# One-layer attention plus Kronecker-MLP kernel: constant set-up moved between engines, and the separators between waits and instructions reworked

A Trainium2 kernel in raw Bass, reviewed for correctness before it was run.

## The reference

~~~python
import numpy as np
import jax
import jax.numpy as jnp
def _softmax(x, axis=-1):
    return jax.nn.softmax(x, axis=axis)
def _gelu(x):
    return jax.nn.gelu(x, approximate=True)
def _silu(x):
    return jax.nn.silu(x)
def _sigmoid(x):
    return jax.nn.sigmoid(x)
def _layernorm(x, axis=-1, eps=1e-5):
    m = jnp.mean(x, axis=axis, keepdims=True)
    v = jnp.var(x, axis=axis, keepdims=True)
    return (x - m) / jnp.sqrt(v + eps)
def _scatter_add(tgt, idx, src, axis=0):
    return tgt.at[idx].add(src)
def _segment_sum(src, seg, n):
    return jax.ops.segment_sum(src, seg, n)
kernel_name = 'mk_metaformer_d1_conv_nhwc384_1a5eb8'
def setup_inputs(seed: int = 0):
    np.random.seed(seed)
    _w = jnp.asarray
    def _rec_inputs():
        import jax
        import jax.numpy as jnp
        _gk = jax.random.key(seed)
        x = -0.0005963 + 1.001 * jax.random.normal(jax.random.fold_in(_gk, 1), (8, 32, 32, 384), jnp.float32)
        return x
    x = _rec_inputs()
    def _L0_conv_setup():
        import jax, jax.numpy as jnp
        import numpy as np
        B, H, W, DIM = (8, 32, 32, 384)
        HEAD_DIM = 32
        NUM_HEADS = DIM // HEAD_DIM
        ATTN_DIM = NUM_HEADS * HEAD_DIM
        GP_NUM = 20
        key = jax.random.key(seed)
        k1, k2, k3, k4 = jax.random.split(key, 4)
        x = jax.random.normal(k1, (B, H, W, DIM), dtype=jnp.float32)
        W_qkv = jax.random.normal(k2, (DIM, 3 * ATTN_DIM), dtype=jnp.float32) * DIM ** (-0.5)
        gp_w = jax.random.normal(k3, (GP_NUM, DIM), dtype=jnp.float32) * DIM ** (-0.5)
        t_param = jnp.ones((1,), dtype=jnp.float32)
        W_proj = jax.random.normal(k4, (ATTN_DIM, DIM), dtype=jnp.float32) * ATTN_DIM ** (-0.5)
        return {'x': x, 'W_qkv': W_qkv, 'gp_w': gp_w, 't_param': t_param, 'W_proj': W_proj}
    _L0_conv_all = _L0_conv_setup()
    _L0_conv_in = {k: v for k, v in _L0_conv_all.items() if k in ('W_qkv', 'gp_w', 't_param', 'W_proj', )}
    del _L0_conv_all
    def _L0_ffn_setup():
        import jax, jax.numpy as jnp
        import numpy as np
        D_MODEL = 384
        D_FF = 1536
        key = jax.random.key(seed)
        k_x, k1, k2, k3, k4 = jax.random.split(key, 5)
        std = 0.02
        return {'x': jax.random.normal(k_x, (16, 2048, D_MODEL), dtype=jnp.float32), 'c_fc_1': std * jax.random.normal(k1, (1536, 32), dtype=jnp.float32), 'c_fc_2': std * jax.random.normal(k2, (1, 12), dtype=jnp.float32), 'c_proj_1': std * jax.random.normal(k3, (32, 1536), dtype=jnp.float32), 'c_proj_2': std * jax.random.normal(k4, (12, 1), dtype=jnp.float32)}
    _L0_ffn_all = _L0_ffn_setup()
    _L0_ffn_in = {k: v for k, v in _L0_ffn_all.items() if k in ('c_fc_1', 'c_fc_2', 'c_proj_1', 'c_proj_2', )}
    del _L0_ffn_all
    return {
        "x": x,
        "L0_conv_W_qkv": _L0_conv_in["W_qkv"],
        "L0_conv_gp_w": _L0_conv_in["gp_w"],
        "L0_conv_t_param": _L0_conv_in["t_param"],
        "L0_conv_W_proj": _L0_conv_in["W_proj"],
        "L0_ffn_c_fc_1": _L0_ffn_in["c_fc_1"],
        "L0_ffn_c_fc_2": _L0_ffn_in["c_fc_2"],
        "L0_ffn_c_proj_1": _L0_ffn_in["c_proj_1"],
        "L0_ffn_c_proj_2": _L0_ffn_in["c_proj_2"],
    }
def reference(x, L0_conv_W_qkv, L0_conv_gp_w, L0_conv_t_param, L0_conv_W_proj, L0_ffn_c_fc_1, L0_ffn_c_fc_2, L0_ffn_c_proj_1, L0_ffn_c_proj_2):
    import jax
    import jax.numpy as jnp
    def _L0_conv_ref(x, W_qkv, gp_w, t_param, W_proj):
        import jax, jax.numpy as jnp
        import numpy as np
        B, H, W, DIM = (8, 32, 32, 384)
        HEAD_DIM = 32
        NUM_HEADS = DIM // HEAD_DIM
        ATTN_DIM = NUM_HEADS * HEAD_DIM
        GP_NUM = 20
        b, h, w, c = x.shape
        n = h * w
        scale = HEAD_DIM ** (-0.5)
        qkv = x.reshape(b, n, c) @ W_qkv
        q, k, v = jnp.split(qkv, 3, axis=-1)
        q = q.reshape(b, n, NUM_HEADS, HEAD_DIM).transpose(0, 2, 1, 3)
        k = k.reshape(b, n, NUM_HEADS, HEAD_DIM).transpose(0, 2, 1, 3)
        v = v.reshape(b, n, NUM_HEADS, HEAD_DIM).transpose(0, 2, 1, 3)
        attn = jax.nn.softmax(jnp.einsum('bhnd,bhmd->bhnm', q, k) * scale, axis=-1)
        gp = gp_w.reshape(NUM_HEADS, GP_NUM, HEAD_DIM)
        t = jax.nn.softplus(t_param)[0]
        gw = jax.nn.softmax(jnp.einsum('bhnd,hmd->bhnm', q, gp) / t, axis=-1)
        group_weight = jnp.einsum('bhnm,bhkm->bhnk', gw, gw)
        attn = attn * group_weight
        attn = attn / (attn.sum(axis=2, keepdims=True) + 1e-08)
        out = jnp.einsum('bhnm,bhmd->bhnd', attn, v)
        out = out.transpose(0, 2, 1, 3).reshape(b, h, w, ATTN_DIM)
        return out @ W_proj
    def _L0_ffn_ref(x, c_fc_1, c_fc_2, c_proj_1, c_proj_2):
        import jax, jax.numpy as jnp
        import numpy as np
        D_MODEL = 384
        D_FF = 1536
        w_fc = jnp.kron(c_fc_1, c_fc_2)
        w_proj = jnp.kron(c_proj_1, c_proj_2)
        h = x @ w_fc.T
        h = jax.nn.gelu(h, approximate=False)
        out = h @ w_proj.T
        return out
    def _gn(v, G=32, eps=1e-5):
        B_, H_, W_, C_ = v.shape
        g = v.reshape(B_, H_, W_, G, C_ // G)
        m = jnp.mean(g, axis=(1, 2, 4), keepdims=True)
        s = jnp.var(g, axis=(1, 2, 4), keepdims=True)
        return ((g - m) / jnp.sqrt(s + eps)).reshape(v.shape)
    def _ln_c(v, eps=1e-6):
        m = jnp.mean(v, axis=-1, keepdims=True)
        s = jnp.var(v, axis=-1, keepdims=True)
        return (v - m) / jnp.sqrt(s + eps)
    def _ln_t(v, eps=1e-5):
        m = jnp.mean(v, axis=-1, keepdims=True)
        s = jnp.var(v, axis=-1, keepdims=True)
        return (v - m) / jnp.sqrt(s + eps)
    def _to_tokens(v):
        B_, H_, W_, C_ = v.shape
        return v.reshape(B_, H_ * W_, C_)
    def _from_tokens(t, like):
        return t.reshape(like.shape)
    x = x + _L0_conv_ref(_ln_c(x), L0_conv_W_qkv, L0_conv_gp_w, L0_conv_t_param, L0_conv_W_proj)
    t = _to_tokens(x)
    t = t + _L0_ffn_ref(_ln_t(t), L0_ffn_c_fc_1, L0_ffn_c_fc_2, L0_ffn_c_proj_1, L0_ffn_c_proj_2)
    x = _from_tokens(t, x)
    return x
_drawn_inputs = setup_inputs
def setup_inputs(seed=0):
    import zlib
    import numpy as np
    out = dict(_drawn_inputs(seed))
    spreads = {}
    factors = {'L0_conv_gp_w': 8.0,
     'L0_ffn_c_fc_1': 8.0,
     'L0_ffn_c_fc_2': 8.0,
     'L0_ffn_c_proj_1': 8.0,
     'L0_ffn_c_proj_2': 8.0}
    for name, (base, spread) in spreads.items():
        noise = np.random.default_rng([zlib.crc32(name.encode()), seed]).standard_normal(out[name].shape)
        drawn = base * np.exp(spread * noise) if base else spread * noise
        out[name] = jnp.asarray(drawn.astype(out[name].dtype))
    for name, factor in factors.items():
        out[name] = (out[name] * factor).astype(out[name].dtype)
    return out
~~~

## The kernel before

This version failed with a data race:

~~~text
RaceCondition: Serialization hazard (Pool instruction with Q7 core 6 writing SBUF partitions 96-111 then Pool instruction with Q7 core 0 writing SBUF partitions 96-111): the earlier instruction is Pool instruction #7 and engine Pool is only synchronized with Pool instructions through #4 when the current instruction issues; two Q7 cores both reading, or both writing, the same 16 SBUF partitions at the same time can corrupt data and hang the Pool engine (seen on trn2 hardware). Make the Pool engine wait for the earlier instruction's completion before it issues the current one.
Earlier instruction:
I-407 :  PL Memset out=[dt.float32@gw_set:[[1024, 128], [1, 1024]]] mode=Const constant=0  update:S[const_ok]++1
Current instruction:
I-408 :  PL Memset out=[dt.float32@k_st_set+393216:[[4096, 2], [1, 4096]]] mode=Const constant=1065353216  update:S[const_ok]++1
~~~

~~~python
from contextlib import ExitStack
import concourse.bass as bass
from concourse import mybir
F32 = mybir.dt.float32
F32R = mybir.dt.float32r
ALU = mybir.AluOpType
ACT = mybir.ActivationFunctionType
X = mybir.AxisListType.X
P = 128
BATCH, TOK, DIM = 8, 1024, 384
HEAD_DIM, GP_NUM, FF = 32, 20, 1536
HEADS = DIM // HEAD_DIM
HG = P // HEAD_DIM
GROUPS = HEADS // HG
KC = DIM // P
TT = TOK // P
CH = 512
NC = TOK // CH
KRON = 32
KIN = DIM // KRON
FB = FF // P
NT = HG * TT
SCALE = float(HEAD_DIM) ** -0.5
SPLIT = 3 * HEAD_DIM
AUG = SPLIT + 2
PIECES = 3 * HG * 2
def metaformer_layer(nc, x, w_qkv, w_proj, gp_blocks, t_param, fc1, fc2, p1, p2, out):
    x_t = x.rearrange("b (t p) c -> b t p c", p=P)
    out_t = out.rearrange("b (t p) c -> b t p c", p=P)
    with ExitStack() as ctx:
        def sb(name, shape, dt=F32):
            return ctx.enter_context(nc.sbuf_tensor(name, shape, dt))
        def sem(name):
            return ctx.enter_context(nc.semaphore(name))
        wqkv = sb("wqkv", [P, KC, 3 * DIM])
        wproj = sb("wproj", [P, KC, DIM])
        gpb = sb("gpb", [P, GROUPS, HG * GP_NUM])
        fc1_s = sb("fc1_s", [P, FF], F32R)
        fc2_row = sb("fc2_row", [P, DIM])
        p1_s = sb("p1_s", [P, FB, KRON])
        p2_s = sb("p2_s", [P, DIM])
        ident = sb("ident", [P, P])
        tpar = sb("tpar", [P, 8])
        x_in = sb("x_in", [P, 4, DIM])
        xn_t = sb("xn_t", [P, KC, TOK])
        attn_t = sb("attn_t", [P, GROUPS, TOK])
        y = sb("y", [P, 4, DIM])
        yn = sb("yn", [P, 2, DIM])
        z = sb("z", [P, 4, KRON])
        z_hi = sb("z_hi", [KRON, CH], F32R)
        z_lo = sb("z_lo", [KRON, CH], F32R)
        z_s = sb("z_s", [P, CH], F32R)
        stats = sb("stats", [P, 2, 8])
        rstd = sb("rstd", [P, 2, 1])
        var = sb("var", [P, 2, 1])
        minus_half = sb("minus_half", [P, 1])
        mean = sb("mean", [P, 2, 1])
        q_f = sb("q_f", [P, TOK])
        k_f = sb("k_f", [P, TOK])
        hi = [sb(f"hi{i}", [P, TOK], F32R) for i in range(2)]
        lo = [sb(f"lo{i}", [P, TOK], F32R) for i in range(2)]
        v_s = sb("v_s", [P, TT, P])
        q_st = sb("q_st", [AUG, HG, TOK], F32R)
        k_st = sb("k_st", [AUG, HG, TOK], F32R)
        ga_st = sb("ga_st", [SPLIT, HG, TOK], F32R)
        gb_st = sb("gb_st", [SPLIT, HG, TOK], F32R)
        gw = sb("gw", [P, NT, HEAD_DIM])
        gw_f = q_f
        mlp_part = k_f[:, 0:CH]
        gmax = sb("gmax", [P, NT])
        gsum = sb("gsum", [P, NT])
        grec = sb("grec", [P, NT])
        neg_max = sb("neg_max", [P, NT])
        row_sum = sb("row_sum", [P, NT])
        log_sum = sb("log_sum", [P, NT])
        neg_lse = sb("neg_lse", [P, NT])
        lse_hi = sb("lse_hi", [NT, P], F32R)
        lse_lo = sb("lse_lo", [NT, P], F32R)
        attn = sb("attn", [P, 2 * HG, TOK])
        fc1_raw = attn[:, 0:2, :].rearrange("p a n -> p (a n)")[:, 0:FF]
        csum = sb("csum", [P, 2, HG, NC])
        crec = sb("crec", [P, 2, HG])
        vc = sb("vc", [P, 2, HG, HEAD_DIM])
        ps = ctx.enter_context(nc.psum_tensor("ps", [P, 8, CH], F32))
        def wide(slot):
            return ps[:, 2 * slot:2 * slot + 2, :].rearrange("p a n -> p (a n)")
        weights_in, t_in, ident_ok, const_ok = sem("weights_in"), sem("t_in"), sem("ident_ok"), sem("const_ok")
        t_neg, t_exp, t_act, t_dve, fc1_ok = sem("t_neg"), sem("t_exp"), sem("t_act"), sem("t_dve"), sem("fc1_ok")
        x_in_sem = [sem(f"x_loaded{i}") for i in range(4)]
        x_stat, xn_ok, xn_tp, xn_t_ok = sem("x_stat"), sem("xn_ok"), sem("xn_tp"), sem("xn_t_ok")
        q_mm, k_mm, v_mm = sem("q_mm"), sem("k_mm"), sem("v_mm")
        q_ev, k_ev, v_ev = sem("q_ev"), sem("k_ev"), sem("v_ev")
        split_hi, split_ok, stacked = sem("split_hi"), sem("split_ok"), sem("stacked")
        g_mm, g_shift, g_exp, g_rec, g_ok = sem("g_mm"), sem("g_shift"), sem("g_exp"), sem("g_rec"), sem("g_ok")
        g_tp, g_ev, g_split, g_stacked = sem("g_tp"), sem("g_ev"), sem("g_split"), sem("g_stacked")
        s_mm, s_max, s_exp, s_log = sem("s_mm"), sem("s_max"), sem("s_exp"), sem("s_log")
        lse_ok, lse_tp, lse_split, lse_in = sem("lse_ok"), sem("lse_tp"), sem("lse_split"), sem("lse_in")
        st_mm, st_exp, gg_mm, a_ok, c_ok, vc_ok = sem("st_mm"), sem("st_exp"), sem("gg_mm"), sem("a_ok"), sem("c_ok"), sem("vc_ok")
        av_mm, av_ev = sem("av_mm"), sem("av_ev")
        y_in = [sem(f"y_loaded{i}") for i in range(4)]
        pj_mm, y_ok, y_stat, yn_ok, yf_ok, z_ok = sem("pj_mm"), sem("y_ok"), sem("y_stat"), sem("yn_ok"), sem("yf_ok"), sem("z_ok")
        z_tp, zh_ok, zl_ok, z_in = sem("z_tp"), sem("zh_ok"), sem("zl_ok"), sem("z_in")
        h_mm, h_ok, p_mm, p_ev, e_mm, out_ok = sem("h_mm"), sem("h_ok"), sem("p_mm"), sem("p_ev"), sem("e_mm"), sem("out_ok")
        stored = [sem(f"stored{i}") for i in range(4)]
        dve_step, pool_step, rstd_ok = sem("dve_step"), sem("pool_step"), sem("rstd_ok")
        def immediate(engine):
            engine.wait_ge(const_ok, 2)
        block = ctx.enter_context(nc.Block())
        @block.sync
        def _(sp):
            sp.dma_start(tpar[:, 0:1], t_param).then_inc(t_in, 16)
            for dst, src in ((wqkv[:, :, :], w_qkv), (wproj[:, :, :], w_proj), (gpb[:, :, :], gp_blocks),
                             (fc1_raw[:, :], fc1), (fc2_row[:, :], fc2), (p1_s[:, :, :], p1), (p2_s[:, :], p2)):
                sp.dma_start(dst, src).then_inc(weights_in, 16)
            def stack(pair, dst, signal):
                for j in range(HG):
                    rows = slice(HEAD_DIM * j, HEAD_DIM * (j + 1))
                    for r, part in enumerate(pair):
                        sp.dma_start(dst[HEAD_DIM * r:HEAD_DIM * (r + 1), j, :].bitcast(F32),
                                     part[rows, :].bitcast(F32)).then_inc(signal, 16)
            with sp.Fori(0, BATCH) as b:
                for t in range(TT):
                    sp.wait_ge(xn_tp, b * TT + (t - 3 if t >= 4 else 0))
                    immediate(sp)
                    sp.dma_start(x_in[:, t % 4, :], x_t[b, t]).then_inc(x_in_sem[t % 4], 16)
                for g in range(GROUPS):
                    u = b * GROUPS + g
                    sp.wait_ge(split_ok, u * 2 + 2)
                    sp.wait_ge(av_mm, u * TT)
                    stack((hi[0], hi[0], lo[0]), q_st, stacked)
                    stack((hi[1], lo[1], hi[1]), k_st, stacked)
                    sp.wait_ge(g_split, u + 1)
                    stack((hi[0], hi[0], lo[0]), ga_st, g_stacked)
                    stack((hi[0], lo[0], hi[0]), gb_st, g_stacked)
                    sp.wait_ge(lse_split, u * 2 + 2)
                    for r, part in enumerate((lse_hi, lse_lo)):
                        sp.dma_start(q_st[SPLIT + r:SPLIT + r + 1, :, :].bitcast(F32).rearrange("o h (t n) -> o (h t) n", n=P),
                                     part[:, :].bitcast(F32)).then_inc(lse_in, 16)
                for c in range(NC):
                    for i in range(4):
                        t = 4 * c + i
                        sp.wait_ge(stored[i], 16 * (b * NC + c))
                        immediate(sp)
                        sp.dma_start(y[:, i, :], x_t[b, t]).then_inc(y_in[i], 16)
                    sp.wait_ge(zh_ok, b * NC + c + 1)
                    sp.wait_ge(zl_ok, b * NC + c + 1)
                    for r, part in enumerate((z_hi, z_lo, z_hi, z_lo)):
                        sp.dma_start(z_s[KRON * r:KRON * (r + 1), :].bitcast(F32), part[:, :].bitcast(F32)).then_inc(z_in, 16)
                    for i in range(4):
                        sp.wait_ge(out_ok, b * TT + 4 * c + i + 1)
                        immediate(sp)
                        sp.dma_start(out_t[b, 4 * c + i], y[:, i, :]).then_inc(stored[i], 16)
            for i in range(4):
                sp.wait_ge(stored[i], 16 * BATCH * NC)
        @block.gpsimd
        def _(pool):
            pool.memset(ident[:, :], 0.0).then_inc(pool_step, 1)
            pool.memset(minus_half[:, :], -0.5).then_inc(pool_step, 1)
            pool.memset(gw[:, :, :], 0.0).then_inc(const_ok, 1)
            pool.memset(k_st[SPLIT:AUG, :, :].bitcast(F32), 1.0).then_inc(const_ok, 1)
            pool.wait_ge(pool_step, 2)
            pool.affine_select(out=ident[:, :], in_=ident[:, :], compare_op=ALU.not_equal, fill=1.0, base=0,
                               pattern=[[-1, P]], channel_multiplier=1).then_inc(ident_ok, 1)
            pool.wait_ge(weights_in, 16 * 7)
            pool.tensor_copy(fc1_s[:, :], fc1_raw[:, :]).then_inc(fc1_ok, 1)
            pool.wait_ge(fc1_ok, 1)
            pool.tensor_tensor(fc1_s[64:P, :], fc1_raw[64:P, :], fc1_s[64:P, :].bitcast(F32),
                               ALU.subtract).then_inc(fc1_ok, 1)
            with pool.Fori(0, BATCH) as b:
                for t in range(TT):
                    pool.wait_ge(x_stat, b * TT + t + 1)
                    pool.tensor_tensor(rstd[:, t % 2, :], var[:, t % 2, :], minus_half[:, :],
                                       ALU.pow).then_inc(rstd_ok, 1)
                    pool.wait_ge(rstd_ok, b * 2 * TT + t + 1)
                    immediate(pool)
                    pool.tensor_scalar(x_in[:, t % 4, :], x_in[:, t % 4, :], mean[:, t % 2, :], rstd[:, t % 2, :],
                                       ALU.subtract, ALU.mult).then_inc(xn_ok, 1)
                for g in range(GROUPS):
                    u = b * GROUPS + g
                    for i, (src, ready) in enumerate(((q_f, q_ev), (k_f, k_ev))):
                        pool.wait_ge(ready, u + 1)
                        pool.wait_ge(stacked, u * PIECES * 16)
                        pool.wait_ge(g_stacked, u * PIECES * 16)
                        immediate(pool)
                        pool.tensor_copy(hi[i][:, :], src[:, :]).then_inc(split_hi, 1)
                        pool.wait_ge(split_hi, u * 3 + i + 1)
                        pool.tensor_tensor(lo[i][:, :], src[:, :], hi[i][:, :].bitcast(F32),
                                           ALU.subtract).then_inc(split_ok, 1)
                    pool.wait_ge(g_rec, u + 1)
                    pool.tensor_tensor(gw[:, :, 0:GP_NUM], gw[:, :, 0:GP_NUM],
                                       grec[:, :].unsqueeze(2).broadcast_to([P, NT, GP_NUM]),
                                       ALU.mult).then_inc(g_ok, 1)
                    pool.wait_ge(g_ev, u + 1)
                    pool.wait_ge(stacked, (u + 1) * PIECES * 16)
                    immediate(pool)
                    pool.tensor_copy(hi[0][:, :], gw_f[:, :]).then_inc(split_hi, 1)
                    pool.wait_ge(split_hi, u * 3 + 3)
                    pool.tensor_tensor(lo[0][:, :], gw_f[:, :], hi[0][:, :].bitcast(F32),
                                       ALU.subtract).then_inc(g_split, 1)
                    for m in range(TT):
                        pool.wait_ge(c_ok, u * TT + m + 1)
                        pool.wait_ge(v_ev, u + 1)
                        if m >= 2:
                            pool.wait_ge(av_mm, u * TT + m - 1)
                        pool.tensor_tensor(vc[:, m % 2, :, :],
                                           v_s[:, m, :].rearrange("p (h d) -> p h d", h=HG),
                                           crec[:, m % 2, :].unsqueeze(2).broadcast_to([P, HG, HEAD_DIM]),
                                           ALU.mult).then_inc(vc_ok, 1)
                for t in range(TT):
                    pool.wait_ge(y_stat, b * TT + t + 1)
                    if t >= 2:
                        pool.wait_ge(z_ok, b * TT + t - 1)
                    pool.tensor_tensor(rstd[:, t % 2, :], var[:, t % 2, :], minus_half[:, :],
                                       ALU.pow).then_inc(rstd_ok, 1)
                    pool.wait_ge(rstd_ok, (2 * b + 1) * TT + t + 1)
                    immediate(pool)
                    pool.tensor_scalar(yn[:, t % 2, :], y[:, t % 4, :], mean[:, t % 2, :], rstd[:, t % 2, :],
                                       ALU.subtract, ALU.mult).then_inc(yn_ok, 1)
                    pool.wait_ge(yn_ok, b * TT + t + 1)
                    pool.tensor_tensor(yn[:, t % 2, :], yn[:, t % 2, :], fc2_row[:, :], ALU.mult).then_inc(yf_ok, 1)
        @block.scalar
        def _(act):
            act.wait_ge(t_dve, 1)
            act.activation(tpar[:, 2:3], tpar[:, 1:2], ACT.Exp).then_inc(t_exp, 1)
            act.wait_ge(t_exp, 1)
            act.activation(tpar[:, 3:4], tpar[:, 2:3], ACT.Ln, bias=1.0).then_inc(t_act, 1)
            with act.Fori(0, BATCH) as b:
                for t in range(TT):
                    act.wait_ge(xn_tp, b * TT + t + 1)
                    act.copy(xn_t[:, :, t * P:(t + 1) * P],
                             ps[:, t, 0:DIM].rearrange("p (k n) -> p k n", k=KC)).then_inc(xn_t_ok, 1)
                for g in range(GROUPS):
                    u = b * GROUPS + g
                    act.wait_ge(q_mm, u + 1)
                    act.wait_ge(g_split, u)
                    act.mul(q_f[:, :], wide(0), SCALE).then_inc(q_ev, 1)
                    act.wait_ge(k_mm, u + 1)
                    act.copy(k_f[:, :], wide(1)).then_inc(k_ev, 1)
                    act.wait_ge(v_mm, u + 1)
                    act.wait_ge(vc_ok, u * TT)
                    act.copy(v_s[:, :, :].rearrange("p t n -> p (t n)"), wide(2)).then_inc(v_ev, 1)
                    act.wait_ge(g_shift, u * 2 + 2)
                    act.wait_ge(t_dve, 4)
                    act.activation(gw[:, :, 0:GP_NUM], gw[:, :, 0:GP_NUM], ACT.Exp,
                                   scale=tpar[:, 6:7]).then_inc(g_exp, 1)
                    act.wait_ge(g_tp, u + 1)
                    act.wait_ge(split_ok, u * 2 + 2)
                    act.copy(gw_f[:, :], wide(0)).then_inc(g_ev, 1)
                    for i in range(NT):
                        act.wait_ge(s_max, u * NT + i + 1)
                        act.activation(wide(i % 4), wide(i % 4), ACT.Exp, bias=neg_max[:, i:i + 1],
                                       accum_out=row_sum[:, i:i + 1]).then_inc(s_exp, 1)
                    act.wait_ge(s_exp, (u + 1) * NT)
                    act.activation(log_sum[:, :], row_sum[:, :], ACT.Ln).then_inc(s_log, 1)
                    for i in range(NT):
                        act.wait_ge(st_mm, u * NT + i + 1)
                        if i >= 2 * HG:
                            act.wait_ge(av_mm, u * TT + i // HG - 1)
                        act.activation(attn[:, i % (2 * HG), :], wide(i % 2), ACT.Exp).then_inc(st_exp, 1)
                    act.wait_ge(av_mm, (u + 1) * TT)
                    act.copy(attn_t[:, g, :], wide(3)).then_inc(av_ev, 1)
                for c in range(NC):
                    bc = b * NC + c
                    act.wait_ge(z_tp, bc + 1)
                    act.wait_ge(z_in, 64 * bc)
                    act.copy(z_hi[:, :], ps[0:KRON, 4, :]).then_inc(zh_ok, 1)
                    for f in range(FB):
                        act.wait_ge(h_mm, bc * FB + f + 1)
                        if f >= 2 * HG:
                            act.wait_ge(p_mm, bc * KC + f // 4 - 1)
                        act.activation(attn[:, f % (2 * HG), 0:CH], ps[:, 5 + f % 2, :], ACT.Gelu).then_inc(h_ok, 1)
                    act.wait_ge(p_mm, (bc + 1) * KC)
                    act.copy(mlp_part[:, :], ps[:, 7, :]).then_inc(p_ev, 1)
        @block.tensor
        def _(pe):
            pe.wait_ge(ident_ok, 1)
            pe.wait_ge(const_ok, 2)
            pe.wait_ge(weights_in, 16 * 7)
            pe.wait_ge(fc1_ok, 2)
            with pe.Fori(0, BATCH) as b:
                pe.wait_ge(out_ok, b * TT)
                for t in range(TT):
                    pe.wait_ge(xn_ok, b * TT + t + 1)
                    for k in range(KC):
                        mm = pe.transpose(ps[:, t, k * P:(k + 1) * P], x_in[:, t % 4, k * P:(k + 1) * P], ident[:, :])
                    mm.then_inc(xn_tp, 1)
                pe.wait_ge(xn_t_ok, b * TT + TT)
                for g in range(GROUPS):
                    u = b * GROUPS + g
                    pe.wait_ge(av_ev, u)
                    for part, done in ((0, q_mm), (1, k_mm)):
                        cols = slice(part * DIM + g * P, part * DIM + (g + 1) * P)
                        for c in range(NC):
                            for k in range(KC):
                                mm = pe.matmul(ps[:, 2 * part + c, :], wqkv[:, k, cols],
                                               xn_t[:, k, c * CH:(c + 1) * CH], start=(k == 0), stop=(k == KC - 1))
                        mm.then_inc(done, 1)
                    for t in range(TT):
                        for k in range(KC):
                            mm = pe.matmul(ps[:, 4 + t // 4, (t % 4) * P:(t % 4 + 1) * P],
                                           xn_t[:, k, t * P:(t + 1) * P],
                                           wqkv[:, k, 2 * DIM + g * P:2 * DIM + (g + 1) * P],
                                           start=(k == 0), stop=(k == KC - 1))
                    mm.then_inc(v_mm, 1)
                    pe.wait_ge(q_ev, u + 1)
                    w = HG * GP_NUM
                    for t in range(TT):
                        mm = pe.matmul(ps[:, 6 + t // 4, (t % 4) * w:(t % 4 + 1) * w], q_f[:, t * P:(t + 1) * P],
                                       gpb[:, g, :], start=True, stop=True)
                    mm.then_inc(g_mm, 1)
                    pe.wait_ge(g_ok, u + 1)
                    for t in range(TT):
                        mm = pe.transpose(ps[:, t // 4, (t % 4) * P:(t % 4 + 1) * P],
                                          gw[:, HG * t:HG * (t + 1), :].rearrange("p h m -> p (h m)"), ident[:, :])
                    mm.then_inc(g_tp, 1)
                    pe.wait_ge(stacked, (u + 1) * PIECES * 16)
                    pe.wait_ge(g_ev, u + 1)
                    pe.wait_ge(k_ev, u + 1)
                    pe.wait_ge(v_ev, u + 1)
                    for i in range(NT):
                        h, t = i // TT, i % TT
                        if i >= 4:
                            pe.wait_ge(s_exp, u * NT + i - 3)
                        for c in range(NC):
                            mm = pe.matmul(ps[:, 2 * (i % 4) + c, :], q_st[0:SPLIT, h, t * P:(t + 1) * P],
                                           k_st[0:SPLIT, h, c * CH:(c + 1) * CH], start=True, stop=True)
                        mm.then_inc(s_mm, 1)
                    pe.wait_ge(lse_ok, u + 1)
                    pe.transpose(ps[0:NT, 0, 0:P], neg_lse[:, :], ident[:, :]).then_inc(lse_tp, 1)
                    pe.wait_ge(lse_in, (u + 1) * 32)
                    pe.wait_ge(g_stacked, (u + 1) * PIECES * 16)
                    def weigh_values(m):
                        pe.wait_ge(vc_ok, u * TT + m + 1)
                        for c in range(NC):
                            for h in range(HG):
                                mm = pe.matmul(ps[HEAD_DIM * h:HEAD_DIM * (h + 1), 6 + c, :], vc[:, m % 2, h, :],
                                               attn[:, HG * (m % 2) + h, c * CH:(c + 1) * CH],
                                               start=(m == 0), stop=(m == TT - 1))
                        mm.then_inc(av_mm, 1)
                    for i in range(NT):
                        m, h = i // HG, i % HG
                        if i >= 2:
                            pe.wait_ge(st_exp, u * NT + i - 1)
                        for c in range(NC):
                            mm = pe.matmul(ps[:, 2 * (i % 2) + c, :], k_st[:, h, m * P:(m + 1) * P],
                                           q_st[:, h, c * CH:(c + 1) * CH], start=True, stop=True)
                        mm.then_inc(st_mm, 1)
                        for c in range(NC):
                            if i >= 1:
                                pe.wait_ge(a_ok, u * 2 * NT + 2 * (i - 1) + c + 1)
                            pe.matmul(ps[:, 4 + c, :], ga_st[:, h, m * P:(m + 1) * P],
                                      gb_st[:, h, c * CH:(c + 1) * CH], start=True, stop=True).then_inc(gg_mm, 1)
                        if h == HG - 1 and m > 0:
                            weigh_values(m - 1)
                    weigh_values(TT - 1)
                pe.wait_ge(av_ev, (b + 1) * GROUPS)
                for c in range(NC):
                    bc = b * NC + c
                    pe.wait_ge(out_ok, bc * 4)
                    for i in range(4):
                        t = 4 * c + i
                        for k in range(KC):
                            mm = pe.matmul(ps[:, i, 0:DIM], attn_t[:, k, t * P:(t + 1) * P], wproj[:, k, :],
                                           start=(k == 0), stop=(k == KC - 1))
                        mm.then_inc(pj_mm, 1)
                    for i in range(4):
                        pe.wait_ge(z_ok, b * TT + 4 * c + i + 1)
                        mm = pe.transpose(ps[0:KRON, 4, i * P:(i + 1) * P], z[:, i, :], ident[:, :])
                    mm.then_inc(z_tp, 1)
                    pe.wait_ge(z_in, 64 * (bc + 1))
                    def mlp_out(r):
                        pe.wait_ge(h_ok, bc * FB + 4 * r + 4)
                        for j in range(4):
                            f = 4 * r + j
                            mm = pe.matmul(ps[KRON * j:KRON * (j + 1), 7, :], p1_s[:, f, :],
                                           attn[:, f % (2 * HG), 0:CH], start=(r == 0), stop=(r == FB // 4 - 1))
                        mm.then_inc(p_mm, 1)
                    for f in range(FB):
                        if f >= 2:
                            pe.wait_ge(h_ok, bc * FB + f - 1)
                        pe.matmul(ps[:, 5 + f % 2, :], fc1_s[:, f * P:(f + 1) * P], z_s[:, :],
                                  start=True, stop=True).then_inc(h_mm, 1)
                        if f % 4 == 1 and f > 4:
                            mlp_out(f // 4 - 1)
                    mlp_out(FB // 4 - 1)
                    pe.wait_ge(p_ev, bc + 1)
                    pe.wait_ge(y_ok, b * TT + 4 * c + 4)
                    for i in range(4):
                        pe.matmul(ps[:, i, 0:DIM], mlp_part[:, i * P:(i + 1) * P], p2_s[:, :],
                                  start=True, stop=True).then_inc(e_mm, 1)
        @block.vector
        def _(dve):
            dve.wait_ge(t_in, 16)
            dve.tensor_scalar(tpar[:, 7:8], tpar[:, 0:1], -1.0, None, ALU.mult).then_inc(t_neg, 1)
            dve.wait_ge(t_neg, 1)
            dve.tensor_tensor(tpar[:, 1:2], tpar[:, 0:1], tpar[:, 7:8], ALU.min).then_inc(t_dve, 1)
            dve.wait_ge(t_act, 1)
            dve.scalar_tensor_tensor(tpar[:, 4:5], tpar[:, 0:1], 0.0, tpar[:, 3:4], ALU.max, ALU.add).then_inc(t_dve, 1)
            dve.wait_ge(t_dve, 2)
            dve.tensor_scalar(tpar[:, 5:6], tpar[:, 4:5], SCALE, None, ALU.mult).then_inc(t_dve, 1)
            dve.wait_ge(t_dve, 3)
            dve.reciprocal(tpar[:, 6:7], tpar[:, 5:6]).then_inc(t_dve, 1)
            per_batch = 2 * TT * 3 + GROUPS * (3 + TT)
            with dve.Fori(0, BATCH) as b:
                steps = [0]
                def step(ins):
                    steps[0] += 1
                    ins.then_inc(dve_step, 1)
                    dve.wait_ge(dve_step, b * per_batch + steps[0])
                def layer_stats(src, t, eps, signal):
                    step(dve.bn_stats(stats[:, t % 2, 0:6], src))
                    immediate(dve)
                    step(dve.bn_aggr(stats[:, t % 2, 6:8], stats[:, t % 2, 0:6]))
                    step(dve.tensor_copy(mean[:, t % 2, :], stats[:, t % 2, 6:7]))
                    dve.tensor_scalar(var[:, t % 2, :], stats[:, t % 2, 7:8], eps, None, ALU.add).then_inc(signal, 1)
                for t in range(TT):
                    dve.wait_ge(x_in_sem[t % 4], 16 * (2 * b + t // 4 + 1))
                    if t >= 2:
                        dve.wait_ge(xn_ok, b * TT + t - 1)
                    layer_stats(x_in[:, t % 4, :], t, 1e-6, x_stat)
                for g in range(GROUPS):
                    u = b * GROUPS + g
                    dve.wait_ge(g_mm, u + 1)
                    dve.wait_ge(g_tp, u)
                    n = NT // 2
                    for i in range(2):
                        logits = ps[:, 6 + i, 0:n * GP_NUM].rearrange("p (a m) -> p a m", m=GP_NUM)
                        step(dve.tensor_reduce(gmax[:, n * i:n * (i + 1)], logits, X, ALU.max))
                        dve.tensor_tensor(gw[:, n * i:n * (i + 1), 0:GP_NUM], logits,
                                          gmax[:, n * i:n * (i + 1)].unsqueeze(2).broadcast_to([P, n, GP_NUM]),
                                          ALU.subtract).then_inc(g_shift, 1)
                    dve.wait_ge(g_exp, u + 1)
                    step(dve.tensor_reduce(gsum[:, :], gw[:, :, 0:GP_NUM], X, ALU.add))
                    dve.reciprocal(grec[:, :], gsum[:, :]).then_inc(g_rec, 1)
                    for i in range(NT):
                        dve.wait_ge(s_mm, u * NT + i + 1)
                        dve.tensor_reduce(neg_max[:, i:i + 1], wide(i % 4), X, ALU.max,
                                          negate=True).then_inc(s_max, 1)
                    dve.wait_ge(s_log, u + 1)
                    dve.tensor_tensor(neg_lse[:, :], neg_max[:, :], log_sum[:, :], ALU.subtract).then_inc(lse_ok, 1)
                    dve.wait_ge(lse_tp, u + 1)
                    dve.tensor_copy(lse_hi[:, :], ps[0:NT, 0, 0:P]).then_inc(lse_split, 1)
                    dve.wait_ge(lse_split, u * 2 + 1)
                    dve.tensor_tensor(lse_lo[:, :], ps[0:NT, 0, 0:P], lse_hi[:, :].bitcast(F32),
                                      ALU.subtract).then_inc(lse_split, 1)
                    for i in range(NT):
                        m, h = i // HG, i % HG
                        dve.wait_ge(st_exp, u * NT + i + 1)
                        for c in range(NC):
                            dve.wait_ge(gg_mm, u * 2 * NT + 2 * i + c + 1)
                            a = attn[:, i % (2 * HG), c * CH:(c + 1) * CH]
                            dve.tensor_tensor_reduce(a, ps[:, 4 + c, :], a, 1.0, 0.0, ALU.mult, ALU.add,
                                                     csum[:, m % 2, h, c:c + 1]).then_inc(a_ok, 1)
                        if h == HG - 1:
                            dve.wait_ge(a_ok, (u * NT + i + 1) * 2)
                            if m >= 2:
                                dve.wait_ge(vc_ok, u * TT + m - 1)
                            step(dve.scalar_tensor_tensor(crec[:, m % 2, :], csum[:, m % 2, :, 0], 1e-8,
                                                          csum[:, m % 2, :, 1], ALU.add, ALU.add))
                            dve.reciprocal(crec[:, m % 2, :], crec[:, m % 2, :]).then_inc(c_ok, 1)
                for c in range(NC):
                    bc = b * NC + c
                    for i in range(4):
                        t = 4 * c + i
                        dve.wait_ge(y_in[i], 16 * (bc + 1))
                        dve.wait_ge(pj_mm, b * TT + t + 1)
                        dve.tensor_tensor(y[:, i, :], ps[:, i, 0:DIM], y[:, i, :], ALU.add).then_inc(y_ok, 1)
                        dve.wait_ge(y_ok, b * TT + t + 1)
                        if t >= 2:
                            dve.wait_ge(yn_ok, b * TT + t - 1)
                        layer_stats(y[:, i, :], t, 1e-5, y_stat)
                        dve.wait_ge(yf_ok, b * TT + t + 1)
                        dve.tensor_reduce(z[:, i, :], yn[:, t % 2, :].rearrange("p (j l) -> p j l", l=KIN),
                                          X, ALU.add).then_inc(z_ok, 1)
                    dve.wait_ge(zh_ok, bc + 1)
                    dve.tensor_tensor(z_lo[:, :], ps[0:KRON, 4, :], z_hi[:, :].bitcast(F32),
                                      ALU.subtract).then_inc(zl_ok, 1)
                    for i in range(4):
                        dve.wait_ge(e_mm, b * TT + 4 * c + i + 1)
                        dve.tensor_tensor(y[:, i, :], ps[:, i, 0:DIM], y[:, i, :], ALU.add).then_inc(out_ok, 1)
                assert steps[0] == per_batch, steps
def kernel(x, L0_conv_W_qkv, L0_conv_gp_w, L0_conv_t_param, L0_conv_W_proj,
           L0_ffn_c_fc_1, L0_ffn_c_fc_2, L0_ffn_c_proj_1, L0_ffn_c_proj_2):
    import numpy as np
    import concourse.bacc as bacc
    from concourse.bass_utils import run_bass_kernel_spmd
    def rows(w):
        w = np.asarray(w)
        return np.ascontiguousarray(w.reshape(-1, P, w.shape[1]).transpose(1, 0, 2))
    gp = np.asarray(L0_conv_gp_w).reshape(GROUPS, HG, GP_NUM, HEAD_DIM)
    blocks = np.zeros((HG, HEAD_DIM, GROUPS, HG, GP_NUM), gp.dtype)
    for j in range(HG):
        blocks[j, :, :, j, :] = gp[:, j].transpose(2, 0, 1)
    spread = np.zeros((4, KRON, KRON, KIN), np.asarray(L0_ffn_c_proj_2).dtype)
    for j in range(KRON):
        spread[:, j, j, :] = np.asarray(L0_ffn_c_proj_2)[:, 0]
    arrays = {
        "x": np.ascontiguousarray(np.asarray(x).reshape(BATCH, TOK, DIM)),
        "w_qkv": rows(L0_conv_W_qkv),
        "w_proj": rows(L0_conv_W_proj),
        "gp_blocks": blocks.reshape(P, GROUPS, HG * GP_NUM),
        "t_param": np.ascontiguousarray(np.broadcast_to(np.asarray(L0_conv_t_param).reshape(1, 1), (P, 1))),
        "fc1": np.ascontiguousarray(np.tile(np.asarray(L0_ffn_c_fc_1).T, (4, 1))),
        "fc2": np.ascontiguousarray(np.broadcast_to(np.tile(np.asarray(L0_ffn_c_fc_2)[0], KRON), (P, DIM))),
        "p1": np.ascontiguousarray(np.asarray(L0_ffn_c_proj_1).reshape(KRON, FB, P).transpose(2, 1, 0)),
        "p2": spread.reshape(P, DIM),
    }
    nc = bacc.Bacc("TRN2", target_bir_lowering=False, num_devices=1)
    args = [nc.dram_tensor(name, a.shape, mybir.dt.from_np(a.dtype), kind="ExternalInput").ap()
            for name, a in arrays.items()]
    args.append(nc.dram_tensor("out", (BATCH, TOK, DIM), F32, kind="ExternalOutput").ap())
    metaformer_layer(nc, *args)
    r = run_bass_kernel_spmd(nc, [arrays], core_ids=[0])
    return r.results[0]["out"].reshape(np.asarray(x).shape)
~~~

## The change

The kernel runs layer norm, three groups of four attention heads with a grouped reweighting, the output projection and a factored MLP over eight batches, with hand-written semaphores between five engines. This version moves the fill of the two constant rows of `k_st` from the Pool engine to the Vector engine, so that Pool no longer runs a two-partition write next to a 128-partition one. It also makes Pool wait for the half-height `fc1_s` subtraction before the main loop. The old filler wait on `const_ok` becomes a `sem_inc` on a per-engine counter, so that the preceding wait stands as its own instruction.

~~~diff
--- before.py
+++ after.py
@@ -102,10 +102,11 @@
         z_tp, zh_ok, zl_ok, z_in = sem("z_tp"), sem("zh_ok"), sem("zl_ok"), sem("z_in")
         h_mm, h_ok, p_mm, p_ev, e_mm, out_ok = sem("h_mm"), sem("h_ok"), sem("p_mm"), sem("p_ev"), sem("e_mm"), sem("out_ok")
         stored = [sem(f"stored{i}") for i in range(4)]
         dve_step, pool_step, rstd_ok = sem("dve_step"), sem("pool_step"), sem("rstd_ok")
-        def immediate(engine):
-            engine.wait_ge(const_ok, 2)
+        passed = {"sp": sem("sp_passed"), "pool": sem("pool_passed"), "dve": sem("dve_passed")}
+        def stand_alone(engine, name):
+            engine.sem_inc(passed[name], 1)
         block = ctx.enter_context(nc.Block())
         @block.sync
         def _(sp):
             sp.dma_start(tpar[:, 0:1], t_param).then_inc(t_in, 16)
@@ -120,13 +121,14 @@
                                      part[rows, :].bitcast(F32)).then_inc(signal, 16)
             with sp.Fori(0, BATCH) as b:
                 for t in range(TT):
                     sp.wait_ge(xn_tp, b * TT + (t - 3 if t >= 4 else 0))
-                    immediate(sp)
+                    stand_alone(sp, "sp")
                     sp.dma_start(x_in[:, t % 4, :], x_t[b, t]).then_inc(x_in_sem[t % 4], 16)
                 for g in range(GROUPS):
                     u = b * GROUPS + g
                     sp.wait_ge(split_ok, u * 2 + 2)
+                    stand_alone(sp, "sp")
                     sp.wait_ge(av_mm, u * TT)
                     stack((hi[0], hi[0], lo[0]), q_st, stacked)
                     stack((hi[1], lo[1], hi[1]), k_st, stacked)
                     sp.wait_ge(g_split, u + 1)
@@ -139,50 +141,50 @@
                 for c in range(NC):
                     for i in range(4):
                         t = 4 * c + i
                         sp.wait_ge(stored[i], 16 * (b * NC + c))
-                        immediate(sp)
+                        stand_alone(sp, "sp")
                         sp.dma_start(y[:, i, :], x_t[b, t]).then_inc(y_in[i], 16)
                     sp.wait_ge(zh_ok, b * NC + c + 1)
                     sp.wait_ge(zl_ok, b * NC + c + 1)
                     for r, part in enumerate((z_hi, z_lo, z_hi, z_lo)):
                         sp.dma_start(z_s[KRON * r:KRON * (r + 1), :].bitcast(F32), part[:, :].bitcast(F32)).then_inc(z_in, 16)
                     for i in range(4):
                         sp.wait_ge(out_ok, b * TT + 4 * c + i + 1)
-                        immediate(sp)
+                        stand_alone(sp, "sp")
                         sp.dma_start(out_t[b, 4 * c + i], y[:, i, :]).then_inc(stored[i], 16)
             for i in range(4):
                 sp.wait_ge(stored[i], 16 * BATCH * NC)
         @block.gpsimd
         def _(pool):
             pool.memset(ident[:, :], 0.0).then_inc(pool_step, 1)
             pool.memset(minus_half[:, :], -0.5).then_inc(pool_step, 1)
             pool.memset(gw[:, :, :], 0.0).then_inc(const_ok, 1)
-            pool.memset(k_st[SPLIT:AUG, :, :].bitcast(F32), 1.0).then_inc(const_ok, 1)
             pool.wait_ge(pool_step, 2)
             pool.affine_select(out=ident[:, :], in_=ident[:, :], compare_op=ALU.not_equal, fill=1.0, base=0,
                                pattern=[[-1, P]], channel_multiplier=1).then_inc(ident_ok, 1)
             pool.wait_ge(weights_in, 16 * 7)
             pool.tensor_copy(fc1_s[:, :], fc1_raw[:, :]).then_inc(fc1_ok, 1)
             pool.wait_ge(fc1_ok, 1)
             pool.tensor_tensor(fc1_s[64:P, :], fc1_raw[64:P, :], fc1_s[64:P, :].bitcast(F32),
                                ALU.subtract).then_inc(fc1_ok, 1)
+            pool.wait_ge(fc1_ok, 2)
             with pool.Fori(0, BATCH) as b:
                 for t in range(TT):
                     pool.wait_ge(x_stat, b * TT + t + 1)
                     pool.tensor_tensor(rstd[:, t % 2, :], var[:, t % 2, :], minus_half[:, :],
                                        ALU.pow).then_inc(rstd_ok, 1)
                     pool.wait_ge(rstd_ok, b * 2 * TT + t + 1)
-                    immediate(pool)
+                    stand_alone(pool, "pool")
                     pool.tensor_scalar(x_in[:, t % 4, :], x_in[:, t % 4, :], mean[:, t % 2, :], rstd[:, t % 2, :],
                                        ALU.subtract, ALU.mult).then_inc(xn_ok, 1)
                 for g in range(GROUPS):
                     u = b * GROUPS + g
                     for i, (src, ready) in enumerate(((q_f, q_ev), (k_f, k_ev))):
                         pool.wait_ge(ready, u + 1)
                         pool.wait_ge(stacked, u * PIECES * 16)
                         pool.wait_ge(g_stacked, u * PIECES * 16)
-                        immediate(pool)
+                        stand_alone(pool, "pool")
                         pool.tensor_copy(hi[i][:, :], src[:, :]).then_inc(split_hi, 1)
                         pool.wait_ge(split_hi, u * 3 + i + 1)
                         pool.tensor_tensor(lo[i][:, :], src[:, :], hi[i][:, :].bitcast(F32),
                                            ALU.subtract).then_inc(split_ok, 1)
@@ -191,9 +193,9 @@
                                        grec[:, :].unsqueeze(2).broadcast_to([P, NT, GP_NUM]),
                                        ALU.mult).then_inc(g_ok, 1)
                     pool.wait_ge(g_ev, u + 1)
                     pool.wait_ge(stacked, (u + 1) * PIECES * 16)
-                    immediate(pool)
+                    stand_alone(pool, "pool")
                     pool.tensor_copy(hi[0][:, :], gw_f[:, :]).then_inc(split_hi, 1)
                     pool.wait_ge(split_hi, u * 3 + 3)
                     pool.tensor_tensor(lo[0][:, :], gw_f[:, :], hi[0][:, :].bitcast(F32),
                                        ALU.subtract).then_inc(g_split, 1)
@@ -212,9 +214,9 @@
                         pool.wait_ge(z_ok, b * TT + t - 1)
                     pool.tensor_tensor(rstd[:, t % 2, :], var[:, t % 2, :], minus_half[:, :],
                                        ALU.pow).then_inc(rstd_ok, 1)
                     pool.wait_ge(rstd_ok, (2 * b + 1) * TT + t + 1)
-                    immediate(pool)
+                    stand_alone(pool, "pool")
                     pool.tensor_scalar(yn[:, t % 2, :], y[:, t % 4, :], mean[:, t % 2, :], rstd[:, t % 2, :],
                                        ALU.subtract, ALU.mult).then_inc(yn_ok, 1)
                     pool.wait_ge(yn_ok, b * TT + t + 1)
                     pool.tensor_tensor(yn[:, t % 2, :], yn[:, t % 2, :], fc2_row[:, :], ALU.mult).then_inc(yf_ok, 1)
@@ -389,8 +391,9 @@
                         pe.matmul(ps[:, i, 0:DIM], mlp_part[:, i * P:(i + 1) * P], p2_s[:, :],
                                   start=True, stop=True).then_inc(e_mm, 1)
         @block.vector
         def _(dve):
+            dve.memset(k_st[SPLIT:AUG, :, :].bitcast(F32), 1.0).then_inc(const_ok, 1)
             dve.wait_ge(t_in, 16)
             dve.tensor_scalar(tpar[:, 7:8], tpar[:, 0:1], -1.0, None, ALU.mult).then_inc(t_neg, 1)
             dve.wait_ge(t_neg, 1)
             dve.tensor_tensor(tpar[:, 1:2], tpar[:, 0:1], tpar[:, 7:8], ALU.min).then_inc(t_dve, 1)
@@ -408,9 +411,9 @@
                     ins.then_inc(dve_step, 1)
                     dve.wait_ge(dve_step, b * per_batch + steps[0])
                 def layer_stats(src, t, eps, signal):
                     step(dve.bn_stats(stats[:, t % 2, 0:6], src))
-                    immediate(dve)
+                    stand_alone(dve, "dve")
                     step(dve.bn_aggr(stats[:, t % 2, 6:8], stats[:, t % 2, 0:6]))
                     step(dve.tensor_copy(mean[:, t % 2, :], stats[:, t % 2, 6:7]))
                     dve.tensor_scalar(var[:, t % 2, :], stats[:, t % 2, 7:8], eps, None, ALU.add).then_inc(signal, 1)
                 for t in range(TT):
~~~

## The check

The check is the build for the chip, then a run in the instruction-level simulator with its race detector on. The run must end, and the outputs must be finite and agree with the reference within bounds. The ways it can end:

A. it passes
B. a data race: two accesses to the same memory (SBUF, PSUM or DRAM) that nothing orders, a PSUM bank conflict among them
C. a semaphore race: a wait that different increments can meet, or an increment or clear that is not ordered with a wait and can change what the wait sees
D. deadlock or hang: instructions wait on each other for ever, whether the build finds the cycle, the simulator stops, or the run times out
E. NaN or inf turns up in an output or on the way
F. wrong values: finite, but they differ from the reference by more than the check allows
G. a read of memory that was never written or still holds another tile's data, or an access out of bounds
H. the build refuses the kernel: no space, an operand or instruction that the hardware rules do not allow, or a check of the builder such as low-precision accumulation
I. the chip stops the program with an error

## The review, before the run

**Pool core overlap (the old failure).** The remaining Pool instruction that does not start at partition 0 is the `fc1_s[64:P, :]` subtraction.
- Before it, `pool.wait_ge(fc1_ok, 1)` waits for the full-height copy, which is later than the memsets and `affine_select`.
- After it, the new `pool.wait_ge(fc1_ok, 2)` closes the other side.
- Every Pool operation in the loop covers 128 partitions from 0, so each core keeps its own 16 partitions. The Trainium skill's GPSIMD page describes that fixed ownership.

**`const_ok`.** There are two increments in all, one from Pool (`gw`) and one from Vector (`k_st`). The one remaining waiter is PE with value 2, so both are needed and no other pair can meet it.
- Vector first writes `gw` after `g_mm`, which PE issues after that wait.
- PE reads `k_st` after it.
- The `k_st` DMAs touch rows 0–95 and the memset rows 96–97, so they are disjoint.
- SP, Pool and Vector used the old wait only as filler; no data depended on it.

**`passed` counters.** SP makes 27 increments per batch (216 in all), Pool 25 (200), Vector 16 (128). Nothing waits on them. About 81 semaphores are in use, below the 256 on the core, of which some are reserved.

**SBUF.** The tensors sum to about 52,871 words, or 211,484 bytes per partition. That is under the roughly 208 KiB (212,992) usable on the Trainium skill's SBUF page, and no tensor was added.

**Loop counts.**
- `dve_step`: 16·3 + 3·(3+8) = 81 = `per_batch`.
- `split_hi`: 3 per unit. `rstd_ok`: 16 per batch, waited at `b*2*TT+t+1` and `(2*b+1)*TT+t+1`.
- `stacked` and `g_stacked`: 24 DMAs, 384 per unit, always waited at whole-unit totals. The next unit's DMAs sit behind `av_mm`.
- `gg_mm` and `a_ok`: 64 per unit. `p_mm`: 3 per chunk. `z_in`: 64 per chunk.

**Buffers used again.**
- `x_in`: four slots guarded by `xn_tp`.
- `hi`/`lo`: guarded by `stacked` and `g_stacked`.
- `q_f` aliased as `gw_f`: ACT waits `split_ok` and `g_tp`; the next unit waits `g_split`.
- `k_f` aliased as `mlp_part`: the next `k_mm` follows `e_mm` in PE order.
- `attn` (eight slots): `av_mm ≥ u*TT + i//HG - 1` frees the slots of m−2. Its alias `fc1_raw` is covered by PE's `fc1_ok` 2.
- `vc` and `crec`: two slots, guarded by `av_mm` and `vc_ok`.
- `y`: guarded by `stored[i]`.

**PSUM.**
- Scores rotate over four bank pairs behind `s_exp`.
- The second pass uses banks 0–3 behind `st_exp`, 4–5 behind `a_ok`, and 6–7 for values.
- Value and MLP accumulation open four groups per bank, one per 32-partition quadrant. The Trainium skill's PSUM page says quadrants clear independently.
- Bank 4 passes from PE to ACT to Vector through `z_tp` and `zh_ok`.

**Deadlock.** `weigh_values(m-1)` is issued after tile 4m+3. It needs Vector only through tile 4m−1, and ACT waits one block behind. SP's order (splits, group pieces, lse, y, z, out) never waits for its own later work.

**Uninitialised reads.** `gw` columns 20–31 are zeroed, `q_st` rows 96–97 arrive before `lse_in` is met, and all 128 rows of `z_s` are loaded.

**Numerics.** Hi/lo splits feed the F32R products, the log-sum-exp enters as two rows against ones, and normalisation sums over queries as the reference does. `Gelu` is the exact form, and the Kronecker layouts check out.

**Least trust.** `engine.sem_inc(passed[name], 1)` is new. The builder must accept it directly after a register-valued wait, and the separator must really keep the two apart. The earlier run stopped during set-up, so the main loop has no evidence from that run either.

Chances: A 0.66, B 0.09, C 0.06, D 0.04, E 0.01, F 0.04, G 0.02, H 0.07, I 0.01.

Forecast: A.

## The result

The version passed the check.

## Why

**Pool cores.** The earlier run decides what had to change. Its message sets Q7 core 6 of the 128-partition `gw` memset against Q7 core 0 of the `k_st` memset, both on partitions 96-111. For a Pool instruction that starts at partition 96, the detector therefore counts the cores from the start partition. Pool was synchronised only through instruction #4, and the `gw` memset was #7.

The new version takes that instruction away from Pool: `dve.memset(k_st[SPLIT:AUG, :, :].bitcast(F32), 1.0).then_inc(const_ok, 1)`.

One Pool instruction still starts off partition 0: the subtraction into `fc1_s[64:P, :]`. By the same counting, cores 0-3 serve partitions 64-127 there.
- Ahead of it, `pool.wait_ge(fc1_ok, 1)` waits for the full-height copy, which follows every earlier Pool instruction.
- Behind it stands the new `pool.wait_ge(fc1_ok, 2)`. Without this line, the first `pow` of the loop would wait only on `x_stat`. That signal needs the `x` load and Vector, and does not depend on `fc1_ok`. Cores 4-7 could then read partitions 64-127 while cores 0-3 still read them, the pattern of the message. That variant was not run.

Every other Pool instruction starts at partition 0 and spans 128 partitions.

**`const_ok`.** It gets two increments in the whole program, one from Pool (`gw`) and one from Vector (`k_st`). PE waits for 2, so it needs both, in whichever order they come. A wait for 1 could have been met by either increment, so by itself it would not have ordered PE behind the other write.

The `stack` DMAs write `k_st` rows 0-95 and the memset writes rows 96-97, so they need no order between them. Vector's later writes to `gw` follow `g_mm`, which PE issues after its `const_ok` wait.

**The replaced filler waits.** Nothing on SP, Pool or Vector took its data order from `const_ok`. The new `passed` semaphores have one writer each and no waiter: 27, 25 and 16 increments per batch. They can neither race with a wait nor hold one up.

**Counters in the loop.** `stacked` and `g_stacked` gain 24 x 16 = 384 per unit and are waited on only at whole-unit totals. `dve_step` gains 48 + 33 = 81 per batch, the value of `per_batch`, which the code also asserts. A wrong `per_batch` would have put the waits from the second batch on out of step, had the assert not stopped the build.

**Buffers and banks used again.**
- `gw_f` overwrites `q_f` only after `g_tp` (PE has read it) and `split_ok` (Pool has read it). The next unit waits on `g_split`.
- `hi[0]` is refilled after `pool.wait_ge(stacked, (u + 1) * PIECES * 16)`. A wait for `u * PIECES * 16` there could have let Pool overwrite it under the DMAs.
- `attn` has eight slots. Before tile `i`, from tile 8 on, `act.wait_ge(av_mm, u * TT + i // HG - 1)` frees the slots of block m-2.
- Bank 4 of `ps` passes from PE to ACT by `z_tp`, and from ACT to Vector by `zh_ok`.
- The value sums of four heads share a bank, but each lies in its own 32-partition quadrant.

**What the evidence does not settle.** The earlier run stopped in set-up, so it says nothing of how the loop runs; this pass is the only run shown that covers it. Whether `sem_inc` was needed in place of the old filler waits was not run, nor was the effect of leaving the separators out. The pass gives no figure for the distance from the reference.

## On a chip

No run on a chip is shown. The simulator run leaves open real engine timing, the accuracy of the activation functions and of the hi/lo F32R products on silicon, and whether the separators matter there. This rests on the code; the Pool core hazard has chip evidence in the tool message's "seen on trn2 hardware".

## The review in hindsight

The forecast was right. The deciding step was to look for the Pool instruction that still starts off partition 0 and to close it on both sides, with `pool.wait_ge(fc1_ok, 1)` before and `pool.wait_ge(fc1_ok, 2)` after. The counts for `const_ok` and `passed` then covered the changed semaphores; whether the builder accepts `sem_inc` stayed open, as the review says.

Its statement that each core keeps "its own 16 partitions" in the loop holds, because all the loop's Pool instructions start at partition 0, as the review says. The fixed ownership it cites in support does not explain the hazard by itself. The message above names core 0 on partitions 96-111, which fixed ownership would give to core 6; under that rule alone the earlier report could not have arisen.

It could also have used the earlier run for the build risk. That version reached the simulator with the same tensors, so the changed lines, chiefly `sem_inc` with its three new semaphores and the Vector memset, were what was still open for letter H.

## What to carry to other kernels

When the race detector reports two Pool instructions with different Q7 cores on the same partitions, list every Pool instruction whose start partition is not 0 and check for a completion wait on both sides of each one. Read the core numbers in the message: here they count from the instruction's start partition. When an initialising write moves to another engine, recount its semaphore and check that the remaining waiter needs every increment.
